# A change to a kernel

A Trainium2 kernel in raw Bass. Each change is traced through the code before it is run; then its result is given, and at the end why.

## The inputs

The reference program's inputs, by name, type and shape:

~~~text
x: float32 [64, 32, 256]
cond_2048: float32 [64, 256]
L0_cond_ada_w: float32 [256, 1536]
L0_cond_ada_b: float32 [1536]
L0_cond_qkv_w: float32 [256, 6144]
L0_cond_qkv_b: float32 [6144]
L0_cond_out_w: float32 [2048, 256]
L0_cond_out_b: float32 [256]
L0_cond_ffn_w1: float32 [256, 1024]
L0_cond_ffn_b1: float32 [1024]
L0_cond_ffn_w2: float32 [1024, 256]
L0_cond_ffn_b2: float32 [256]
L1_cond_W_ih: float32 [256, 768]
L1_cond_W_hh: float32 [256, 768]
L1_cond_b_ih: float32 [768]
L1_cond_b_hh: float32 [768]
L2_cond_rms_weight: float32 [256]
L2_cond_Wk: float32 [256, 256]
L2_cond_Wo: float32 [256, 256]
L2_cond_ln_gamma: float32 [256]
L2_cond_ln_beta: float32 [256]
L3_cond_coupling: float32 [256, 256]
L3_cond_bias: float32 [256]
~~~

## The kernel

This version passes the check below. Parts that the changes do not touch are left out, as marked.

~~~python
import numpy as np
import concourse.bass as bass
from concourse import mybir
F32 = mybir.dt.float32
F32R = mybir.dt.float32r
BF16 = mybir.dt.bfloat16
ACT = mybir.ActivationFunctionType
ALU = mybir.AluOpType
AX = mybir.AxisListType
P = 128
B, T, D = 64, 32, 256
KC = D // P
TOK = B * T
NG = 4
GT = TOK // NG
GB = B // NG
NT = GT // P
BT = P // T
HEADS, DH = 16, 128
NU = 4
HU = HEADS // NU
INNER = HEADS * DH
MLP = 4 * D
MC = MLP // P
NBLK, BLK = 8, T // 8
DT, EPSILON, ALPHA, BETA, CLAMP = 0.01, 0.08, 0.7, 0.8, 20.0
LN_EPS = 1e-6
A_P = EPSILON * DT / 2
WARM_GRU, WARM_RK = 32, 20
VEC = {}
_at = 0
for _name, _n in (("ada_b", 12), ("qkv_b", 48), ("out_b", 2), ("ffn_b1", 8), ("ffn_b2", 2), ("b_ih", 6),
                  ("b_hh", 6), ("rms_w", 2), ("ln_gamma", 2), ("ln_beta", 2), ("l3_bias", 2)):
    VEC[_name] = _at
    _at += _n
NVEC = _at
SHIFT1, SCALE1, GATE1, SHIFT2, SCALE2, GATE2 = range(6)
SOFT = ("max", "sub", "sum", "recip", "norm", "tr0", "tr1", "tr2", "tr3")
GATE = ("gate0", "add0", "gate1", "add1")
GRU_DVE = ("pre_r", "pre_z", "r_bias", "n_base", "z_h", "r_hn", "pre_n", "zc_n", "h")
GRU_ACT = ("r", "z", "zc", "n")
GRU_PE = ("r", "z", "hn")
RK_ACT = ("tanh", "square")
RK_DVE = ("Z1", "w1", "B1", "e2", "q2",
          "Z2", "w2", "B2", "e3", "q3",
          "Z3", "w3", "R", "S2", "B3", "e4", "q4",
          "Z4", "S3", "w4", "B4", "S4", "p_raw", "p", "e1", "q_raw", "q")
RK_POOL = ("Ea", "M1", "Eb", "M2", "R1", "R1t", "S1", "M3")
def at(step, events, name):
    return step * len(events) + events.index(name) + 1
def build(nc, xT, cond, ada_w, qkv_w, out_w, ffn_w1, ffn_w2, w_ih, w_hh, wk, wo, coup, vecs, out):
    from contextlib import ExitStack
    ctx = ExitStack()
    base = (nc.sbuf_base + 127) // 128 * 128
    end = nc.sbuf_usable_end
    KB = 1024
    def place(name, shape, dtype, offset):
        size = (int(np.prod(shape[1:])) * (2 if dtype == BF16 else 4) + 31) // 32 * 32
        assert offset + size <= end, (name, offset + size, end)
        return nc.alloc_sbuf_tensor_at(name, shape, dtype, offset=offset), offset + size
    def row(at_, *tiles):
        made = []
        for name, shape, dtype in tiles:
            t, at_ = place(name, shape, dtype, at_)
            made.append(t)
        return (*made, at_)
    with ctx:
        x_all, ada, vec, cnd, ones, eps_t, gb, idle, perm = row(
            base, ("x_all", [P, KC, TOK], F32), ("ada", [P, 12, B], F32), ("vec", [P, NVEC], F32),
            ("cnd", [P, KC, B], F32), ("ones", [P, P], F32),
            ("eps_t", [P, 8], F32), ("gb", [P, 8], F32), ("idle", [P, P], BF16))
# ... lines 72 to 87 left out
        assert f_w <= a_w
        (xtb, xorig, fc, fsq, frs, gel, ysc, ih_raw, hh, ih_hi, ih_lo, wk_sb, wo_sb, cp, f_end) = row(
            a_w, ("xtb", [P, KC, T, B], F32), ("xorig", [P, KC, TOK], F32), ("fc", [P, KC, GT], F32),
            ("fsq", [P, KC, GT], F32), ("frs", [P, GT], F32), ("gel", [P, 2, GT], F32), ("ysc", [P, GT], F32),
            ("ih_raw", [P, KC, 3 * D], F32), ("hh", [P, KC, 3 * D], F32),
            ("ih_hi", [P, KC, 3 * D], F32R), ("ih_lo", [P, KC, 3 * D], F32R),
            ("wk_sb", [P, KC, D], F32), ("wo_sb", [P, KC, D], F32), ("cp", [P, KC, D], F32))
        (gi, y_hi, y_lo, ht, ar, az, rg, zg, zcg, ng, rb, nb, zh, rn, pn, zn, bhn, g_end) = row(
            perm, ("gi", [P, 6, T, B], F32), ("y_hi", [P, KC, TOK], F32R), ("y_lo", [P, KC, TOK], F32R),
            ("ht", [P, KC, B], F32), *[(n, [P, KC, B], F32) for n in (
                "ar", "az", "rg", "zg", "zcg", "ng", "rb", "nb", "zh", "rn", "pn", "zn", "bhn")])
        (yt, h_all, g_all, d_all, blk, keys, keys2, wqr, s_rs, s_sc, s_at, s_mx, s_wb, att, l_end) = row(
            perm, ("yt", [P, KC, T, B], F32), ("h_all", [P, KC, T, B], F32), ("g_all", [P, KC, T, B], F32),
            ("d_all", [P, KC, T + 1, B], F32),
            ("blk", [P, KC, NBLK, B], F32), ("keys", [P, KC, NBLK * B], F32), ("keys2", [P, KC, NBLK * B], F32),
            ("wqr", [P, KC, P], F32), ("s_rs", [P, NBLK * B], F32), ("s_sc", [P, NBLK, B], F32),
            ("s_at", [P, NBLK, B], F32), ("s_mx", [P, 2, B], F32), ("s_wb", [P, NBLK, B], F32),
            ("att", [P, KC, B], F32))
        assert g_end <= a_w and l_end <= a_w
        RKN = ("q", "th", "qsq", "w", "Bk", "Z", "e_a", "e_b", "e_c", "e_d", "M", "Mt", "Ea", "Eb", "R1", "R",
               "R1t", "S1", "S2", "S3", "S4", "pr", "p", "k_a", "k_b", "third", "qraw", "q2", "q3", "q4")
        rk = {}
        off = a_w + 16 * KB
        for n in RKN:
            rk[n], off = place("rk_" + n, [P, KC, B], F32, off)
        assert off <= a_w + 32 * KB
        ps = ctx.enter_context(nc.psum_tensor("ps", [P, 8, 512], F32))
        PJ = (0, 1)
        SB = 2
        OB = (3, 4)
        YB = (5, 6)
        TB = 7
        def sem(name):
            return ctx.enter_context(nc.semaphore(name))
# ... lines 122 to 128 left out
        proj_done, act_evac, dve_evac, scores_done, soft, exp_done = (sem(n) for n in (
            "proj_done", "act_evac", "dve_evac", "scores_done", "soft", "exp_done"))
        pv_done, ohi_done, olo_done, out_done, gate_done = (sem(n) for n in (
            "pv_done", "ohi_done", "olo_done", "out_done", "gate_done"))
        l2_pe, l2_dve, l2_act, l2_pool, m_hi_s, m_lo_s, fw_hi, fw_lo = (sem(n) for n in (
            "l2_pe", "l2_dve", "l2_act", "l2_pool", "m_hi_s", "m_lo_s", "fw_hi", "fw_lo"))
        up_done, gel_done, glo_done, down_done, fgate, ffn_out = (sem(n) for n in (
            "up_done", "gel_done", "glo_done", "down_done", "fgate", "ffn_out"))
        iw_hi, iw_lo, y_split, gi_mm, gi_act = (sem(n) for n in (
            "iw_hi", "iw_lo", "y_split", "gi_mm", "gi_act"))
        h0, gru_pe, gru_act, gru_dve, gru_out = (sem(n) for n in ("h0", "gru_pe", "gru_act", "gru_dve", "gru_out"))
        p_pe, p_dve, p_act, p_pool = (sem(n) for n in ("p_pe", "p_dve", "p_act", "p_pool"))
        rk_pe, rk_act, rk_dve, rk_pool, rk_mt, rk_out, rk0, stored = (sem(n) for n in (
            "rk_pe", "rk_act", "rk_dve", "rk_pool", "rk_mt", "rk_out", "rk0", "stored"))
        def col(name, i):
            return vec[:, VEC[name] + i:VEC[name] + i + 1]
        def ada_rows(which, g, c=None):
            lo = 2 * which
            bs = bass.ds(g * GB, GB) if not isinstance(g, int) else slice(g * GB, g * GB + GB)
            if c is not None:
                return ada[:, lo + c, bs].unsqueeze(2).to_broadcast([P, GB, T])
            return ada[:, lo:lo + 2, bs].unsqueeze(3).to_broadcast([P, KC, GB, T])
        def group(tile, g, c=None):
            ts = bass.ds(g * GT, GT) if not isinstance(g, int) else slice(g * GT, g * GT + GT)
            return tile[:, :, ts] if c is None else tile[:, c, ts]
        def by_batch(ap):
            return ap.rearrange("p (b t) -> p b t", t=T)
        counts_from_one = {"pe": (pv_done, out_done, down_done, gi_mm),
                           "act": (gel_done, gi_act),
                           "dve": (olo_done, gate_done, glo_done, fgate, gru_dve, rk_dve),
                           "pool": (ffn_out, gru_out, rk_out)}
        def start_counts(engine, name):
            for s in counts_from_one[name]:
                engine.sem_inc(s, 1)
        block = ctx.enter_context(nc.Block())
        @block.sync
        def _(sp):
            sp.dma_start(vec[:, :], vecs).then_inc(ld_v, 16)
            sp.dma_start(cnd[:, :, :], cond).then_inc(ld_v, 16)
            sp.dma_start(x_all[:, :, 0:GT], xT[:, :, 0:GT]).then_inc(ld_x0, 16)
            sp.dma_start(ada_sb[:, :, :], ada_w).then_inc(ld_ada, 16)
            sp.dma_start(BD[:, 0:12, :].rearrange("p a b -> p (a b)"), qkv_w[0, :, 0, :]).then_inc(ld_w[0], 16)
            sp.dma_start(stage[:, :, :].rearrange("p a b -> p (a b)"), qkv_w[0, :, 1, :]).then_inc(ld_w[1], 16)
            sp.dma_start(x_all[:, :, GT:TOK], xT[:, :, GT:TOK]).then_inc(ld_x, 16)
            n = 0
            for u in range(1, NU + 1):
                for kc in range(KC if u < NU else 0):
                    if n == 0:
                        sp.wait_ge(w_rdy, 2)
                    else:
                        sp.wait_ge(pool_w, 2 * n)
                    sp.dma_start(stage[:, :, :].rearrange("p a b -> p (a b)"),
                                 qkv_w[u, :, kc, :]).then_inc(ld_stage, 16)
                    n += 1
                sp.wait_ge(pool_w, 2 * n)
                sp.dma_start(stage[:, 0:2, :].rearrange("p a b -> p (a b)"),
                             out_w[:, HU * (u - 1) * D:HU * u * D]).then_inc(ld_stage, 16)
                n += 1
            sp.wait_ge(proj_done, 12 * NU * NG)
            sp.dma_start(f1_raw[:, :, :], ffn_w1).then_inc(ld_ffn, 16)
            sp.dma_start(f2_raw[:, :, :], ffn_w2).then_inc(ld_ffn, 16)
            sp.wait_ge(gate_done, 1 + len(GATE) * NG)
            sp.wait_ge(out_done, 1 + HEADS * NG)
            sp.dma_start(xorig[:, :, :], xT).then_inc(ld_late, 16)
            sp.dma_start(ih_raw[:, :, :], w_ih).then_inc(ld_late, 16)
            sp.dma_start(hh[:, :, :], w_hh).then_inc(ld_late, 16)
            sp.dma_start(wk_sb[:, :, :], wk).then_inc(ld_late, 16)
            sp.dma_start(wo_sb[:, :, :], wo).then_inc(ld_late, 16)
            sp.dma_start(cp[:, :, :], coup).then_inc(ld_late, 16)
            for i in range(4):
                sp.wait_ge(rk_out, 1 + 8 * (i + 1))
                sp.dma_start(out[:, :, 8 * i:8 * i + 8, :], xtb[:, :, 8 * i:8 * i + 8, :]).then_inc(stored, 16)
            sp.wait_ge(stored, 64)
        @block.tensor
        def _(pe):
            start_counts(pe, "pe")
            def three(out_, pairs, first=True, last=True):
                n = 3 * len(pairs)
                i = 0
                for lh, ll, rh, rl in pairs:
                    for lhsT, rhs in ((lh, rh), (ll, rh), (lh, rl)):
                        r = pe.matmul(out_, lhsT, rhs, start=first and i == 0, stop=last and i == n - 1)
                        i += 1
                return r
            def stat(src, s):
                for c in range(KC):
                    r = pe.matmul(ps[:, TB, :], ones[:, :], src[c], start=c == 0, stop=c == KC - 1)
                r.then_inc(s, 1)
            def ln_mean(g):
                if not isinstance(g, int) or g:
                    pe.wait_ge(ln_act, 2 * g)
                    pe.wait_ge(ld_x, 16)
                else:
                    pe.wait_ge(ld_x0, 16)
                stat([group(x_all, g, c) for c in range(KC)], ln_pe)
            def ln_var(g):
                pe.wait_ge(ln_act, 2 * g + 1)
                stat([sq[:, c, :] for c in range(KC)], ln_pe)
            def proj(n, ng, u, piece):
# ... lines 228 to 235 left out
                if p >= 2 or not (isinstance(n, int) and n == 0):
                    pe.wait_ge(act_evac if p % 2 == 0 else dve_evac, 6 * n + p // 2)
                o = ps[:, PJ[p % 2], :]
                if kind == "v":
# ... lines 240 to 247 left out
            def scores(n, h):
                pe.wait_ge(act_evac, 6 * n + h + 1)
                pe.wait_ge(dve_evac, 6 * n + h + 1)
                if h == 0 and not (isinstance(n, int) and n == 0):
                    pe.wait_ge(soft, len(SOFT) * (n - 1) + 2)
                for i in range(NT):
                    for j in range(BT):
                        t = slice(i * P + j * T, i * P + j * T + T)
                        r = pe.matmul(ps[j * T:j * T + T, SB, (i * HU + h) * T:(i * HU + h) * T + T],
                                      qk[:, 0, h % 2, t], qk[:, 1, h % 2, t], start=True, stop=True)
                r.then_inc(scores_done, 1)
            def pv(U, h):
                if h == 0:
                    pe.wait_ge(soft, len(SOFT) * (U + 1))
                    pe.wait_ge(act_evac, 6 * (U + 1))
                    pe.wait_ge(dve_evac, 6 * (U + 1))
                pe.wait_ge(olo_done, 1 + 4 * U + max(h - 1, 0))
                for i in range(NT):
                    r = pe.matmul(ps[:, OB[h % 2], i * P:i * P + P], V[:, i, h * DH:h * DH + DH],
                                  BD[:, i * HU + h, :], start=True, stop=True)
                r.then_inc(pv_done, 1)
            def head_sum(U, u, h, g):
                pe.wait_ge(olo_done, 1 + 4 * U + h + 1)
                if h == 0:
                    pe.wait_ge(pool_w, 6 * (u + 1) if u < 3 else 20)
                    if u == 0:
                        pe.wait_ge(gate_done, 1 + len(GATE) * g)
                k = HU * u + h
                for c in range(KC):
                    cs = slice(c * P, c * P + P)
                    r = three(ps[:, YB[c], :], [(wo_hi[:, k, cs], wo_lo[:, k, cs], o_hi[:, h % 2, :], o_lo[:, h % 2, :])],
                              first=k == 0, last=k == HEADS - 1)
                r.then_inc(out_done, 1)
# ... lines 281 to 290 left out
            FIRST = [("q", 0), ("k", 0), ("q", 1), ("k", 1), ("S", 0), ("q", 2), ("k", 2), ("S", 1), ("q", 3), ("k", 3),
                     ("S", 2), ("v", 0), ("S", 3), ("v", 1), ("v", 2), ("v", 3)]
            STEP = [("q", 0), ("k", 0), ("q", 1), ("k", 1), ("S", 0), ("q", 2), ("k", 2), ("S", 1), ("PV", 0), ("q", 3),
# ... lines 294 to 311 left out
            def attention(g, last):
                for u in range(NU):
                    U = NU * g + u
                    if not last and u == 0:
                        ln_mean(g + 1)
                    if not last and u == 1:
                        ln_var(g + 1)
                    run(STEP, U, u, g, not (last and u == NU - 1))
# ... lines 320 to 322 left out
            def l2_mean(g):
                if not isinstance(g, int) or g:
                    pe.wait_ge(l2_act, 2 * g)
                else:
                    pe.wait_ge(gate_done, 1 + len(GATE) * NG)
                    pe.wait_ge(ln_act, 2 * NG)
                stat([group(x_all, g, c) for c in range(KC)], l2_pe)
            def l2_var(g):
                pe.wait_ge(l2_act, 2 * g + 1)
                stat([fsq[:, c, :] for c in range(KC)], l2_pe)
# ... lines 333 to 358 left out
            def keep_warm(n):
                for _ in range(n):
                    pe.matmul(ps[:, TB, 0:P], idle[:, :], idle[:, :], start=True, stop=True)
            def input_gates(j, m):
                if m == 0:
                    pe.wait_ge(y_split, 2 * j + 2)
                pe.wait_ge(gi_act, 1 + 6 * j + max(m - 1, 0))
                ms = slice(m * P, m * P + P)
                js = slice(0, GT) if isinstance(j, int) and j == 0 else bass.ds(GT * j, GT)
                three(ps[:, PJ[m % 2], :], [(ih_hi[:, c, ms], ih_lo[:, c, ms], y_hi[:, c, js], y_lo[:, c, js])
                                            for c in range(KC)]).then_inc(gi_mm, 1)
# ... lines 370 to 417 left out
            with pe.Fori(0, T) as t:
                for k in range(4):
                    pe.wait_ge(rk_act, 8 * t + 2 * k + 1)
                    for c in range(KC):
                        for kk in range(KC):
                            r = pe.matmul(ps[:, SB if k % 2 == 0 else OB[0], c * B:c * B + B], cp[:, kk, c * P:c * P + P],
                                          rk["th"][:, kk, :], start=kk == 0, stop=kk == KC - 1)
                    r.then_inc(rk_pe, 1)
                    keep_warm(WARM_RK)
        @block.scalar
        def _(act):
            start_counts(act, "act")
            def ln_square(g):
                act.wait_ge(ln_dve, 2 * g + 1)
                if not isinstance(g, int) or g:
                    act.wait_ge(ln_pe, 2 * g)
                act.activation(sq[:, :, :], xc[:, :, :], ACT.Square).then_inc(ln_act, 1)
            def ln_sqrt(g):
                act.wait_ge(ln_pe, 2 * g + 2)
                if not isinstance(g, int) or g:
                    act.wait_ge(ln_pool, 3 * g)
                act.activation(rs[:, :], ps[:, TB, :], ACT.Sqrt, bias=eps_t[:, 0:1]).then_inc(ln_act, 1)
            def high(g):
                act.wait_ge(ln_pool, 3 * g + 3)
                if not isinstance(g, int) or g:
                    act.wait_ge(proj_done, 48 * g)
                act.activation(x_hi[:, :, :], xc[:, :, :], ACT.Copy).then_inc(x1_hi, 1)
            def query(n, u, h):
                act.wait_ge(proj_done, 12 * n + 2 * h + 1)
                if h >= 2 or not (isinstance(n, int) and n == 0):
                    act.wait_ge(scores_done, 4 * n + h - 1)
                else:
                    act.wait_ge(ada_mm, 1)
                act.activation(qk[:, 0, h % 2, :], ps[:, PJ[0], :], ACT.Identity,
                               bias=col("qkv_b", HU * u + h)).then_inc(act_evac, 1)
            def value(n, i):
                act.wait_ge(proj_done, 12 * n + 8 + i + 1)
                if not (isinstance(n, int) and n == 0):
                    act.wait_ge(pv_done, 1 + 4 * n)
                act.activation(V[:, i, :], ps[:, PJ[0], :], ACT.Copy).then_inc(act_evac, 1)
            def exp(U):
                act.wait_ge(soft, len(SOFT) * U + 2)
                act.activation(Pr[:, :, :], Pr[:, :, :], ACT.Exp, scale=DH ** -0.5).then_inc(exp_done, 1)
            def out_high(U, u, h):
                act.wait_ge(pv_done, 1 + 4 * U + h + 1)
                act.wait_ge(out_done, 1 + 4 * U + max(h - 1, 0))
                act.activation(o_hi[:, h % 2, :], ps[:, OB[h % 2], :], ACT.Identity,
                               bias=col("qkv_b", 2 * HEADS + HU * u + h)).then_inc(ohi_done, 1)
# ... lines 466 to 477 left out
            def attention(g, last):
                for u in range(NU):
                    U = NU * g + u
# ... lines 481 to 506 left out
            def l2_square(g):
                act.wait_ge(l2_dve, 2 * g + 1)
                if not isinstance(g, int) or g:
                    act.wait_ge(l2_pe, 2 * g)
                act.activation(fsq[:, :, :], fc[:, :, :], ACT.Square).then_inc(l2_act, 1)
            def l2_sqrt(g):
                act.wait_ge(l2_pe, 2 * g + 2)
                if not isinstance(g, int) or g:
                    act.wait_ge(l2_pool, 3 * g)
                act.activation(frs[:, :], ps[:, TB, :], ACT.Sqrt, bias=eps_t[:, 0:1]).then_inc(l2_act, 1)
            def m_high(g):
                act.wait_ge(l2_pool, 3 * g + 3)
                if not isinstance(g, int) or g:
                    act.wait_ge(up_done, MC * g)
                act.activation(m_hi[:, :, :], fc[:, :, :], ACT.Copy).then_inc(m_hi_s, 1)
            def ffn(g, last):
                for m in range(MC):
                    act.wait_ge(up_done, MC * g + m + 1)
                    act.wait_ge(glo_done, 1 + MC * g + max(m - 1, 0))
                    act.activation(gel[:, m % 2, :], ps[:, PJ[m % 2], :], ACT.Gelu,
                                   bias=col("ffn_b1", m)).then_inc(gel_done, 1)
# ... lines 528 to 548 left out
            def gates_out(j, m):
                act.wait_ge(gi_mm, 1 + 6 * j + m + 1)
                ts = slice(0, 8) if isinstance(j, int) and j == 0 else bass.ds(8 * j, 8)
                act.activation(gi[:, m, ts, :].rearrange("p t b -> p (t b)"), ps[:, PJ[m % 2], :],
                               ACT.Identity, bias=gb[:, m:m + 1]).then_inc(gi_act, 1)
            for m in range(6):
                gates_out(0, m)
            def recur(t, j, s_, last):
                def wait_dve(name):
                    act.wait_ge(gru_dve, 1 + at(t, GRU_DVE, name))
                wait_dve("pre_r")
                act.activation(rg[:, :, :], ar[:, :, :], ACT.Sigmoid).then_inc(gru_act, 1)
                wait_dve("pre_z")
                act.activation(zg[:, :, :], az[:, :, :], ACT.Sigmoid).then_inc(gru_act, 1)
                act.activation(zcg[:, :, :], az[:, :, :], ACT.Sigmoid, scale=-1.0).then_inc(gru_act, 1)
                wait_dve("pre_n")
                act.activation(ng[:, :, :], pn[:, :, :], ACT.Tanh).then_inc(gru_act, 1)
                if not last and s_ >= 2:
                    gates_out(j + 1, s_ - 2)
# ... lines 568 to 580 left out
                act.wait_ge(p_dve, 19 + 3 * j)
                if j:
                    act.wait_ge(p_pe, 4 + 2 * j)
                act.activation(fsq[:, :, :], fc[:, :, :], ACT.Square).then_inc(p_act, 1)
                act.wait_ge(p_pe, 6 + 2 * j)
                act.activation(frs[:, :], ps[:, TB, :], ACT.Sqrt, bias=eps_t[:, 0:1]).then_inc(p_act, 1)
            act.activation(gb[:, 7:8], gb[:, 0:1], ACT.Tanh)
            act.wait_ge(rk0, 2)
            with act.Fori(0, T) as t:
                for k in range(4):
                    qk_ = rk[("q", "q2", "q3", "q4")[k]]
                    if k:
                        act.wait_ge(rk_dve, 1 + at(t, RK_DVE, ("q2", "q3", "q4")[k - 1]))
                    else:
                        act.wait_ge(rk_dve, 1 + len(RK_DVE) * t)
                    act.activation(rk["th"][:, :, :], qk_[:, :, :], ACT.Tanh).then_inc(rk_act, 1)
                    act.activation(rk["qsq"][:, :, :], qk_[:, :, :], ACT.Square).then_inc(rk_act, 1)
        @block.vector
        def _(dve):
            start_counts(dve, "dve")
            dve.memset(idle[:, :], 0.0)
            dve.memset(ones[:, :], 1.0 / D)
            dve.memset(eps_t[:, :], LN_EPS).then_inc(consts, 1)
            def ln_center(g):
                dve.wait_ge(ln_pe, 2 * g + 1)
                if not isinstance(g, int) or g:
                    dve.wait_ge(x1_lo, g)
                dve.tensor_tensor(xc[:, :, :], group(x_all, g),
                                  ps[:, TB, :].unsqueeze(1).to_broadcast([P, KC, GT]), ALU.subtract).then_inc(ln_dve, 1)
            def ln_recip(g):
                dve.wait_ge(ln_act, 2 * g + 2)
                dve.reciprocal(rs[:, :], rs[:, :]).then_inc(ln_dve, 1)
            def low(g):
                dve.wait_ge(x1_hi, g + 1)
                dve.tensor_tensor(x_lo[:, :, :], xc[:, :, :], x_hi[:, :, :].bitcast(F32), ALU.subtract).then_inc(x1_lo, 1)
            def key(n, u, h):
                dve.wait_ge(proj_done, 12 * n + 2 * h + 2)
                if h >= 2 or not (isinstance(n, int) and n == 0):
                    dve.wait_ge(scores_done, 4 * n + h - 1)
                dve.tensor_scalar(qk[:, 1, h % 2, :], ps[:, PJ[1], :], col("qkv_b", HEADS + HU * u + h), None,
                                  ALU.add).then_inc(dve_evac, 1)
            def value(n, i):
                dve.wait_ge(proj_done, 12 * n + 8 + i + 1)
                if not (isinstance(n, int) and n == 0):
                    dve.wait_ge(pv_done, 1 + 4 * n)
                dve.tensor_copy(V[:, i, :], ps[:, PJ[1], :]).then_inc(dve_evac, 1)
            def out_low(U, u, h):
                dve.wait_ge(ohi_done, 4 * U + h + 1)
                dve.scalar_tensor_tensor(o_lo[:, h % 2, :], ps[:, OB[h % 2], :], col("qkv_b", 2 * HEADS + HU * u + h),
                                         o_hi[:, h % 2, :].bitcast(F32), ALU.add, ALU.subtract).then_inc(olo_done, 1)
            def soft_wait(U, name):
                dve.wait_ge(soft, at(U, SOFT, name))
            S = ps[:, SB, :].rearrange("p (a s) -> p a s", s=T)
            whole = [P, NT * HU, T]
            def soft_a(U):
                dve.wait_ge(scores_done, 4 * U + 4)
                dve.reduce_max(mx[:, :], S, axis=AX.X).then_inc(soft, 1)
                soft_wait(U, "max")
                dve.tensor_tensor(Pr[:, :, :], S, mx[:, :].unsqueeze(2).to_broadcast(whole), ALU.subtract).then_inc(soft, 1)
            def soft_b(U):
                dve.wait_ge(exp_done, U + 1)
                dve.reduce_sum(sm[:, :], Pr[:, :, :], axis=AX.X).then_inc(soft, 1)
                soft_wait(U, "sum")
                dve.reciprocal(sm[:, :], sm[:, :]).then_inc(soft, 1)
                soft_wait(U, "recip")
                dve.tensor_tensor(Pr[:, :, :], Pr[:, :, :], sm[:, :].unsqueeze(2).to_broadcast(whole), ALU.mult).then_inc(soft, 1)
            def soft_c(U):
                soft_wait(U, "norm")
                dve.wait_ge(pv_done, 1 + 4 * U)
                for j in range(BT):
                    js = slice(j * T, j * T + T)
                    dve.transpose(BD[js, :, js], Pr[js, :, :]).then_inc(soft, 1)
            def gate(g):
                scratch = Pr[:, :, :].rearrange("p a s -> p (a s)")
                dve.wait_ge(out_done, 1 + 16 * g + 16)
                for c in range(KC):
                    if c:
                        dve.wait_ge(gate_done, 1 + at(g, GATE, "add0"))
                    dve.scalar_tensor_tensor(by_batch(scratch), by_batch(ps[:, YB[c], :]), col("out_b", c),
                                             ada_rows(GATE1, g, c), ALU.add, ALU.mult).then_inc(gate_done, 1)
                    dve.wait_ge(gate_done, 1 + at(g, GATE, f"gate{c}"))
                    dve.tensor_tensor(group(x_all, g, c), group(x_all, g, c), scratch, ALU.add).then_inc(gate_done, 1)
            ln_center(0)
            dve.wait_ge(ld_v, 32)
# ... lines 665 to 671 left out
            for kc, src in enumerate((BD[:, 0:12, :].rearrange("p a b -> p (a b)"),
                                      stage[:, :, :].rearrange("p a b -> p (a b)"))):
                dve.wait_ge(w_hi0, kc + 1)
                dve.tensor_tensor(W_lo[:, 0, kc, :, :].rearrange("p a b -> p (a b)"), src,
                                  W_hi[:, 0, kc, :, :].rearrange("p a b -> p (a b)").bitcast(F32),
                                  ALU.subtract).then_inc(w_rdy, 1)
            dve.wait_ge(w_rdy, 1)
            dve.memset(BD[:, :, :], 0.0).then_inc(ada_dn, 1)
# ... lines 680 to 685 left out
            def attention(g, last):
                for u in range(NU):
                    U = NU * g + u
# ... lines 689 to 719 left out
            def l2_center(g):
                dve.wait_ge(l2_pe, 2 * g + 1)
                if not isinstance(g, int) or g:
                    dve.wait_ge(m_lo_s, g)
                dve.tensor_tensor(fc[:, :, :], group(x_all, g),
                                  ps[:, TB, :].unsqueeze(1).to_broadcast([P, KC, GT]), ALU.subtract).then_inc(l2_dve, 1)
            def l2_recip(g):
                dve.wait_ge(l2_act, 2 * g + 2)
                dve.reciprocal(frs[:, :], frs[:, :]).then_inc(l2_dve, 1)
            def m_low(g):
                dve.wait_ge(m_hi_s, g + 1)
                dve.tensor_tensor(m_lo[:, :, :], fc[:, :, :], m_hi[:, :, :].bitcast(F32), ALU.subtract).then_inc(m_lo_s, 1)
            def ffn(g, last):
                for m in range(MC):
                    dve.wait_ge(gel_done, 1 + 2 * (MC * g + m) + 2)
                    dve.tensor_tensor(g_lo[:, m, :], gel[:, m % 2, :], g_hi[:, m, :].bitcast(F32),
                                      ALU.subtract).then_inc(glo_done, 1)
                    if m == 1 and not last:
                        l2_center(g + 1)
# ... lines 739 to 742 left out
                for c in range(KC):
                    dve.wait_ge(down_done, 1 + KC * g + c + 1)
                    dve.wait_ge(ffn_out, 1 + 4 * g + 2 * c)
                    dve.scalar_tensor_tensor(by_batch(ysc[:, :]), by_batch(ps[:, YB[c], :]), col("ffn_b2", c),
                                             ada_rows(GATE2, g, c), ALU.add, ALU.mult).then_inc(fgate, 1)
            l2_center(0)
            l2_recip(0)
            dve.wait_ge(fw_hi, 1)
            dve.tensor_tensor(f1_lo[:, :, :], f1_raw[:, :, :], f1_hi[:, :, :].bitcast(F32), ALU.subtract).then_inc(fw_lo, 1)
            dve.wait_ge(fw_hi, 2)
            dve.tensor_tensor(f2_lo[:, :, :], f2_raw[:, :, :], f2_hi[:, :, :].bitcast(F32), ALU.subtract).then_inc(fw_lo, 1)
            m_low(0)
            with dve.Fori(0, NG - 1) as g:
                ffn(g, False)
            ffn(NG - 1, True)
            dve.wait_ge(iw_hi, 1)
            dve.tensor_tensor(ih_lo[:, :, :], ih_raw[:, :, :], ih_hi[:, :, :].bitcast(F32), ALU.subtract).then_inc(iw_lo, 1)
            dve.wait_ge(down_done, 1 + KC * NG)
            dve.wait_ge(glo_done, 1 + MC * NG)
# ... lines 762 to 766 left out
            def recur(t):
                def half(bank):
                    return ps[:, bank, 0:KC * B].rearrange("p (c b) -> p c b", b=B)
                def gates(part):
                    return gi[:, KC * part:KC * part + KC, bass.ds(t, 1), :].rearrange("p c t b -> p c (t b)")
                def mine(name):
                    dve.wait_ge(gru_dve, 1 + at(t, GRU_DVE, name))
                dve.wait_ge(gru_pe, at(t, GRU_PE, "r"))
                dve.tensor_tensor(ar[:, :, :], half(SB), gates(0), ALU.add).then_inc(gru_dve, 1)
                dve.wait_ge(gru_pe, at(t, GRU_PE, "z"))
                dve.tensor_tensor(az[:, :, :], half(OB[0]), gates(1), ALU.add).then_inc(gru_dve, 1)
                dve.wait_ge(gru_act, at(t, GRU_ACT, "r"))
                dve.tensor_tensor(rb[:, :, :], rg[:, :, :], bhn[:, :, :], ALU.mult).then_inc(gru_dve, 1)
                mine("r_bias")
                dve.tensor_tensor(nb[:, :, :], rb[:, :, :], gates(2), ALU.add).then_inc(gru_dve, 1)
                dve.wait_ge(gru_act, at(t, GRU_ACT, "z"))
                dve.tensor_tensor(zh[:, :, :], zg[:, :, :], ht[:, :, :], ALU.mult).then_inc(gru_dve, 1)
                dve.wait_ge(gru_pe, at(t, GRU_PE, "hn"))
                dve.tensor_tensor(rn[:, :, :], half(OB[1]), rg[:, :, :], ALU.mult).then_inc(gru_dve, 1)
                mine("r_hn")
                dve.tensor_tensor(pn[:, :, :], rn[:, :, :], nb[:, :, :], ALU.add).then_inc(gru_dve, 1)
                dve.wait_ge(gru_act, at(t, GRU_ACT, "n"))
                dve.tensor_tensor(zn[:, :, :], ng[:, :, :], zcg[:, :, :], ALU.mult).then_inc(gru_dve, 1)
                dve.wait_ge(gru_out, 1 + t)
                mine("zc_n")
                dve.tensor_tensor(ht[:, :, :], zn[:, :, :], zh[:, :, :], ALU.add).then_inc(gru_dve, 1)
            with dve.Fori(0, T // 8) as j:
                dve.wait_ge(gi_act, 1 + 6 * (j + 1))
                for s_ in range(8):
                    recur(8 * j + s_)
            dve.wait_ge(gru_out, 1 + T)
            dve.wait_ge(gru_dve, 1 + len(GRU_DVE) * T)
            seq = [0]
            def step(r):
                seq[0] += 1
                r.then_inc(p_dve, 1)
            def done():
                dve.wait_ge(p_dve, seq[0])
# ... lines 805 to 847 left out
                dve.wait_ge(p_act, 5 + 2 * j)
                step(dve.reciprocal(frs[:, :], frs[:, :]))
                done()
                step(dve.tensor_tensor(yj, fc[:, :, :], frs[:, :].unsqueeze(1).to_broadcast([P, KC, GT]), ALU.mult))
            dve.tensor_copy(rk["q"][:, :, :], cnd[:, :, :])
            dve.wait_ge(p_pool, 20)
            dve.tensor_tensor(rk["e_a"][:, :, :], d_all[:, :, 0, :], cnd[:, :, :], ALU.subtract).then_inc(rk0, 2)
            dve.wait_ge(rk0, 2)
            r_ = {n: rk[n][:, :, :] for n in rk}
            STT = dve.scalar_tensor_tensor
            with dve.Fori(0, T) as t:
                def mine(name):
                    dve.wait_ge(rk_dve, 1 + at(t, RK_DVE, name))
                def pool(name):
                    dve.wait_ge(rk_pool, at(t, RK_POOL, name))
                def sq_done(k):
                    dve.wait_ge(rk_act, 8 * t + 2 * k + 2)
                def a_of(k):
                    return ps[:, SB if k % 2 == 0 else OB[0], 0:KC * B].rearrange("p (c b) -> p c b", b=B)
                def inc(r):
                    r.then_inc(rk_dve, 1)
                M, Ad = ALU.mult, ALU.add
                names = ("q", "q2", "q3", "q4")
                es = ("e_a", "e_b", "e_c", "e_d")
                coef = (DT / 2, DT / 2, DT)
                for k in range(3):
                    ck, pk = coef[k], coef[k] * EPSILON
                    if k:
                        mine(f"e{k + 1}")
                    else:
                        dve.wait_ge(rk_dve, 1 + len(RK_DVE) * t)
                    inc(STT(r_["Z"], r_[es[k]], ck, r_["q"], M, Ad))
                    sq_done(k)
                    inc(STT(r_["w"], r_["qsq"], -3.0, r_[names[k]], Ad, M))
                    if k == 2:
                        pool("R1t")
                        inc(STT(r_["R"], r_["q3"], 2 / 3, r_["R1t"], M, Ad))
                        pool("S1")
                        inc(STT(r_["S2"], r_["e_c"], -2.0, r_["S1"], M, Ad))
                    mine(f"w{k + 1}")
                    inc(STT(r_["Bk"], r_["w"], -ck / 3, r_["Z"], M, Ad))
                    pool(f"M{k + 1}")
                    inc(STT(r_[es[k + 1]], r_[names[k]], -pk, r_["M"], M, Ad))
                    dve.wait_ge(rk_pe, 4 * t + k + 1)
                    mine(f"B{k + 1}")
                    inc(STT(r_[names[k + 1]], a_of(k), ck, r_["Bk"], M, Ad))
                c4 = DT / 6
                mine("e4")
                inc(STT(r_["Z"], r_["e_d"], c4, r_["R"], M, Ad))
                inc(STT(r_["S3"], r_["e_d"], -(1 - A_P * BETA), r_["S2"], M, Ad))
                sq_done(3)
                inc(STT(r_["w"], r_["qsq"], -3.0 - 1 / c4, r_["q4"], Ad, M))
                mine("w4")
                inc(STT(r_["Bk"], r_["w"], -c4 / 3, r_["Z"], M, Ad))
                mine("S3")
                inc(STT(r_["S4"], r_["q4"], A_P, r_["S3"], M, Ad))
                mine("S4")
                inc(STT(r_["pr"], r_["S4"], 1 / 3, h_all[:, :, bass.ds(t, 1), :].rearrange("p c t b -> p c (t b)"), M, Ad))
                mine("p_raw")
                inc(dve.tensor_scalar(r_["p"], r_["pr"], CLAMP, -CLAMP, ALU.min, ALU.max))
                mine("p")
                pool("M3")
                inc(dve.tensor_tensor(r_["e_a"], d_all[:, :, bass.ds(t + 1, 1), :].rearrange("p c t b -> p c (t b)"),
                                      r_["p"], ALU.subtract))
                dve.wait_ge(rk_pe, 4 * t + 4)
                mine("B4")
                inc(STT(r_["qraw"], a_of(3), c4, r_["Bk"], M, Ad))
                mine("q_raw")
                dve.wait_ge(rk_out, 1 + t)
                inc(dve.tensor_scalar(r_["q"], r_["qraw"], CLAMP, -CLAMP, ALU.min, ALU.max))
        @block.gpsimd
        def _(pool):
            start_counts(pool, "pool")
            TT, TS = pool.tensor_tensor, pool.tensor_scalar
            def modulate(buf, factors, which_scale, which_shift, g, s_dve, s_pool):
                pool.wait_ge(s_dve, 2 * g + 2)
                TT(buf[:, :, :], buf[:, :, :], factors[:, :].unsqueeze(1).to_broadcast([P, KC, GT]), ALU.mult).then_inc(s_pool, 1)
                pool.wait_ge(s_pool, 3 * g + 1)
                b4 = buf[:, :, :].rearrange("p c (b t) -> p c b t", t=T)
                for i, (which, op) in enumerate(((which_scale, ALU.mult), (which_shift, ALU.add))):
                    for c in range(KC):
                        r = TT(b4[:, c], b4[:, c], ada_rows(which, g, c), op)
                    r.then_inc(s_pool, 1)
                    if i == 0:
                        pool.wait_ge(s_pool, 3 * g + 2)
# ... lines 933 to 935 left out
            def split(hi, lo, src):
                nonlocal n
                pool.wait_ge(ld_stage, 16 * (n + 1))
                TS(hi, src, 1.0, 0.0, ALU.mult, ALU.add).then_inc(pool_w, 1)
                pool.wait_ge(pool_w, 2 * n + 1)
                TT(lo, src, hi.bitcast(F32), ALU.subtract).then_inc(pool_w, 1)
                n += 1
            flat = stage[:, :, :].rearrange("p a b -> p (a b)")
# ... lines 944 to 952 left out
            def finish(g):
                for c in range(KC):
                    pool.wait_ge(fgate, 1 + KC * g + c + 1)
                    TT(ysc[:, :], ysc[:, :], group(x_all, g, c), ALU.add).then_inc(ffn_out, 1)
                    if c == 0:
                        pool.wait_ge(ld_late, 96)
                    pool.wait_ge(ffn_out, 1 + 4 * g + 2 * c + 1)
                    dst = xtb[:, c, :, bass.ds(g * GB, GB)] if not isinstance(g, int) else xtb[:, c, :, g * GB:g * GB + GB]
                    TT(dst.rearrange("p t b -> p b t"), by_batch(ysc[:, :]), by_batch(group(xorig, g, c)),
                       ALU.add).then_inc(ffn_out, 1)
            modulate(fc, frs, SCALE2, SHIFT2, 0, l2_dve, l2_pool)
            with pool.Fori(0, NG - 1) as g:
# ... lines 965 to 967 left out
            def split_inputs(j):
                t8, at8 = (slice(0, 8), slice(0, GT)) if isinstance(j, int) else (bass.ds(8 * j, 8), bass.ds(GT * j, GT))
                for c in range(KC):
                    r = pool.tensor_copy(y_hi[:, c, at8], xtb[:, c, t8, :].rearrange("p t b -> p (t b)"))
                r.then_inc(y_split, 1)
                pool.wait_ge(y_split, 2 * j + 1)
                TT(y_lo[:, :, at8], xtb[:, :, t8, :].rearrange("p c t b -> p c (t b)"), y_hi[:, :, at8].bitcast(F32),
                   ALU.subtract).then_inc(y_split, 1)
            def keep_state(t):
                pool.wait_ge(gru_dve, 1 + len(GRU_DVE) * t + len(GRU_DVE))
                xt = xtb[:, :, bass.ds(t, 1), :].rearrange("p c t b -> p c (t b)") if not isinstance(t, int) else xtb[:, :, t, :]
                TT(xt, xt, ht[:, :, :], ALU.add).then_inc(gru_out, 1)
            pool.wait_ge(ffn_out, 1 + 4 * NG)
            pool.wait_ge(down_done, 1 + KC * NG)
            split_inputs(0)
            with pool.Fori(0, NG - 1) as j:
                for s_ in range(8):
                    keep_state(8 * j + s_)
                    if s_ == 0:
                        split_inputs(j + 1)
            for s_ in range(8):
                keep_state(8 * (NG - 1) + s_)
            pool.wait_ge(gru_out, 1 + T)
            pool.memset(d_all[:, :, T, :], 0.0)
            for name, value in (("k_a", -A_P * BETA), ("k_b", -2 * A_P * BETA), ("third", 1 / 3)):
                pool.memset(rk[name][:, :, :], value)
            for j in range(4):
                js = slice(8 * j, 8 * j + 8)
                pool.wait_ge(p_dve, 21 + 3 * j)
                def flatc(tile, c):
                    return tile[:, c, js, :].rearrange("p t b -> p (t b)")
                for c in range(KC):
                    r = TS(flatc(yt, c), flatc(yt, c), col("ln_gamma", c), col("ln_beta", c), ALU.mult, ALU.add)
                r.then_inc(p_pool, 1)
                pool.wait_ge(p_pool, 5 * j + 1)
                TT(xtb[:, :, js, :].rearrange("p c t b -> p c (t b)"), xtb[:, :, js, :].rearrange("p c t b -> p c (t b)"),
                   yt[:, :, js, :].rearrange("p c t b -> p c (t b)"), ALU.add).then_inc(p_pool, 1)
                pool.wait_ge(p_pool, 5 * j + 2)
                for c in range(KC):
                    r = TS(flatc(d_all, c), flatc(xtb, c), 1.0, col("l3_bias", c), ALU.mult, ALU.add)
                r.then_inc(p_pool, 1)
                pool.wait_ge(p_pool, 5 * j + 3)
                for c in range(KC):
                    TS(flatc(g_all, c), flatc(d_all, c), A_P * BETA, -A_P * ALPHA, ALU.mult, ALU.add)
                    r = TS(flatc(h_all, c), flatc(d_all, c), 1 - A_P * BETA / 3, A_P * ALPHA / 3, ALU.mult, ALU.add)
                r.then_inc(p_pool, 2)
            pool.wait_ge(rk0, 2)
            pool.wait_ge(p_pool, 20)
            r_ = {n: rk[n][:, :, :] for n in rk}
            with pool.Fori(0, T) as t:
                gt = g_all[:, :, bass.ds(t, 1), :].rearrange("p c t b -> p c (t b)")
                def dve_(name):
                    pool.wait_ge(rk_dve, 1 + at(t, RK_DVE, name))
                def mine(name):
                    pool.wait_ge(rk_pool, at(t, RK_POOL, name))
                def linear(k, e, E):
                    TT(r_["Mt"], r_[e], r_["k_a" if E == "Ea" else "k_b"], ALU.mult).then_inc(rk_mt, 1)
                    pool.wait_ge(rk_mt, 3 * t + k + 1)
                    TT(r_["M"], r_["Mt"], r_[E], ALU.add).then_inc(rk_pool, 1)
                pool.wait_ge(rk_dve, 1 + len(RK_DVE) * t)
                TT(r_["Ea"], r_["e_a"], gt, ALU.add).then_inc(rk_pool, 1)
                mine("Ea")
                linear(0, "e_a", "Ea")
                TT(r_["Eb"], r_["Ea"], gt, ALU.add).then_inc(rk_pool, 1)
                dve_("e2")
                linear(1, "e_b", "Ea")
                dve_("q2")
                TT(r_["R1"], r_["q2"], r_["q"], ALU.subtract).then_inc(rk_pool, 1)
                mine("R1")
                TT(r_["R1t"], r_["R1"], r_["third"], ALU.mult).then_inc(rk_pool, 1)
                TT(r_["S1"], r_["e_a"], r_["e_b"], ALU.subtract).then_inc(rk_pool, 1)
                dve_("e3")
                mine("Eb")
                linear(2, "e_c", "Eb")
                xt = xtb[:, :, bass.ds(t, 1), :].rearrange("p c t b -> p c (t b)")
                pool.wait_ge(rk_dve, 1 + len(RK_DVE) * t + len(RK_DVE))
                TT(xt, xt, r_["q"], ALU.add).then_inc(rk_out, 1)
def _features(a):
    a = np.asarray(a)
    return np.moveaxis(a.reshape(-1, P, *a.shape[1:]), 0, 1)
def kernel(**inputs):
    import concourse.bacc as bacc
    from concourse.bass_utils import run_bass_kernel_spmd
    a = {k: np.asarray(v) for k, v in inputs.items()}
    qkv = a["L0_cond_qkv_w"].reshape(KC, P, 3, NU, HU * DH)
    arrays = {
        "xT": _features(a["x"].reshape(TOK, D).T),
        "cond": _features(a["cond_2048"].T),
# ... lines 1056 to 1071 left out
    args = [nc.dram_tensor(k, v.shape, mybir.dt.from_np(v.dtype), kind="ExternalInput").ap() for k, v in arrays.items()]
    out = nc.dram_tensor("out", (P, KC, T, B), F32, kind="ExternalOutput").ap()
# ... lines 1074 to 1078 left out
~~~

## The check

Each version is built for the chip and then run in the instruction-level simulator with its race detector on. The run must end, and the outputs must be finite and agree with the reference within bounds. A version can fail by a data race, a semaphore race, a deadlock, NaN or inf, wrong values, a read of memory that it has not written, or a refusal by the build. The simulator fills memory that was never written with NaN and refuses most reads of bytes that still belong to an earlier tile.

## Change 1, to the kernel above

~~~diff
--- before.py
+++ after.py
@@ -41,11 +41,12 @@
 GRU_ACT = ("r", "z", "zc", "n")
 GRU_PE = ("r", "z", "hn")
 RK_ACT = ("tanh", "square")
-RK_DVE = ("Z1", "w1", "B1", "e2", "q2",
-          "Z2", "w2", "B2", "e3", "q3",
-          "Z3", "w3", "R", "S2", "B3", "e4", "q4",
-          "Z4", "S3", "w4", "B4", "S4", "p_raw", "p", "e1", "q_raw", "q")
-RK_POOL = ("Ea", "M1", "Eb", "M2", "R1", "R1t", "S1", "M3")
+RK_DVE = ("Z1", "w1", "B1", "M1", "e2", "q2",
+          "Z2", "w2", "B2", "M2", "e3", "q3",
+          "Z3", "w3", "R", "S2", "B3", "M3", "e4", "q4",
+          "Z4", "S3", "w4", "B4", "S4", "p_raw", "q_raw", "q", "p", "e1")
+RK_POOL = ("Ea", "Eb", "rows", "R1", "R1t", "S1")
+RK_START = 3
 def at(step, events, name):
     return step * len(events) + events.index(name) + 1
 def build(nc, xT, cond, ada_w, qkv_w, out_w, ffn_w1, ffn_w2, w_ih, w_hh, wk, wo, coup, vecs, out):
@@ -97,15 +98,15 @@
             ("ht", [P, KC, B], F32), *[(n, [P, KC, B], F32) for n in (
                 "ar", "az", "rg", "zg", "zcg", "ng", "rb", "nb", "zh", "rn", "pn", "zn", "bhn")])
         (yt, h_all, g_all, d_all, blk, keys, keys2, wqr, s_rs, s_sc, s_at, s_mx, s_wb, att, l_end) = row(
-            perm, ("yt", [P, KC, T, B], F32), ("h_all", [P, KC, T, B], F32), ("g_all", [P, KC, T, B], F32),
+            perm, ("yt", [P, KC, T, B], F32), ("h_all", [P, KC, T, B], F32), ("g_all", [P, KC, T + 1, B], F32),
             ("d_all", [P, KC, T + 1, B], F32),
             ("blk", [P, KC, NBLK, B], F32), ("keys", [P, KC, NBLK * B], F32), ("keys2", [P, KC, NBLK * B], F32),
             ("wqr", [P, KC, P], F32), ("s_rs", [P, NBLK * B], F32), ("s_sc", [P, NBLK, B], F32),
             ("s_at", [P, NBLK, B], F32), ("s_mx", [P, 2, B], F32), ("s_wb", [P, NBLK, B], F32),
             ("att", [P, KC, B], F32))
         assert g_end <= a_w and l_end <= a_w
-        RKN = ("q", "th", "qsq", "w", "Bk", "Z", "e_a", "e_b", "e_c", "e_d", "M", "Mt", "Ea", "Eb", "R1", "R",
-               "R1t", "S1", "S2", "S3", "S4", "pr", "p", "k_a", "k_b", "third", "qraw", "q2", "q3", "q4")
+        RKN = ("q", "th", "qsq", "w", "Bk", "Z", "e_a", "e_b", "e_c", "e_d", "M", "Ea", "Eb", "R1", "R",
+               "R1t", "S1", "S2", "S3", "S4", "pr", "p", "third", "g_row", "h_row", "d_row", "qraw", "q2", "q3", "q4")
         rk = {}
         off = a_w + 16 * KB
         for n in RKN:
@@ -138,8 +139,8 @@
             "iw_hi", "iw_lo", "y_split", "gi_mm", "gi_act"))
         h0, gru_pe, gru_act, gru_dve, gru_out = (sem(n) for n in ("h0", "gru_pe", "gru_act", "gru_dve", "gru_out"))
         p_pe, p_dve, p_act, p_pool = (sem(n) for n in ("p_pe", "p_dve", "p_act", "p_pool"))
-        rk_pe, rk_act, rk_dve, rk_pool, rk_mt, rk_out, rk0, stored = (sem(n) for n in (
-            "rk_pe", "rk_act", "rk_dve", "rk_pool", "rk_mt", "rk_out", "rk0", "stored"))
+        rk_pe, rk_act, rk_dve, rk_pool, rk_out, rk0, stored = (sem(n) for n in (
+            "rk_pe", "rk_act", "rk_dve", "rk_pool", "rk_out", "rk0", "stored"))
         def col(name, i):
             return vec[:, VEC[name] + i:VEC[name] + i + 1]
         def ada_rows(which, g, c=None):
@@ -159,7 +160,7 @@
                            "pool": (ffn_out, gru_out, rk_out)}
         def start_counts(engine, name):
             for s in counts_from_one[name]:
-                engine.sem_inc(s, 1)
+                engine.sem_inc(s, RK_START if s is rk_dve else 1)
         block = ctx.enter_context(nc.Block())
         @block.sync
         def _(sp):
@@ -590,9 +591,9 @@
                 for k in range(4):
                     qk_ = rk[("q", "q2", "q3", "q4")[k]]
                     if k:
-                        act.wait_ge(rk_dve, 1 + at(t, RK_DVE, ("q2", "q3", "q4")[k - 1]))
+                        act.wait_ge(rk_dve, RK_START + at(t, RK_DVE, ("q2", "q3", "q4")[k - 1]))
                     else:
-                        act.wait_ge(rk_dve, 1 + len(RK_DVE) * t)
+                        act.wait_ge(rk_dve, RK_START + len(RK_DVE) * t - 2)
                     act.activation(rk["th"][:, :, :], qk_[:, :, :], ACT.Tanh).then_inc(rk_act, 1)
                     act.activation(rk["qsq"][:, :, :], qk_[:, :, :], ACT.Square).then_inc(rk_act, 1)
         @block.vector
@@ -857,9 +858,9 @@
             STT = dve.scalar_tensor_tensor
             with dve.Fori(0, T) as t:
                 def mine(name):
-                    dve.wait_ge(rk_dve, 1 + at(t, RK_DVE, name))
+                    dve.wait_ge(rk_dve, RK_START + at(t, RK_DVE, name))
                 def pool(name):
-                    dve.wait_ge(rk_pool, at(t, RK_POOL, name))
+                    dve.wait_ge(rk_pool, 1 + at(t, RK_POOL, name))
                 def sq_done(k):
                     dve.wait_ge(rk_act, 8 * t + 2 * k + 2)
                 def a_of(k):
@@ -875,7 +876,7 @@
                     if k:
                         mine(f"e{k + 1}")
                     else:
-                        dve.wait_ge(rk_dve, 1 + len(RK_DVE) * t)
+                        dve.wait_ge(rk_dve, RK_START + len(RK_DVE) * t)
                     inc(STT(r_["Z"], r_[es[k]], ck, r_["q"], M, Ad))
                     sq_done(k)
                     inc(STT(r_["w"], r_["qsq"], -3.0, r_[names[k]], Ad, M))
@@ -886,7 +887,9 @@
                         inc(STT(r_["S2"], r_["e_c"], -2.0, r_["S1"], M, Ad))
                     mine(f"w{k + 1}")
                     inc(STT(r_["Bk"], r_["w"], -ck / 3, r_["Z"], M, Ad))
-                    pool(f"M{k + 1}")
+                    pool("Ea" if k < 2 else "Eb")
+                    inc(STT(r_["M"], r_[es[k]], -pk * BETA, r_["Ea" if k < 2 else "Eb"], M, Ad))
+                    mine(f"M{k + 1}")
                     inc(STT(r_[es[k + 1]], r_[names[k]], -pk, r_["M"], M, Ad))
                     dve.wait_ge(rk_pe, 4 * t + k + 1)
                     mine(f"B{k + 1}")
@@ -902,19 +905,20 @@
                 mine("S3")
                 inc(STT(r_["S4"], r_["q4"], A_P, r_["S3"], M, Ad))
                 mine("S4")
-                inc(STT(r_["pr"], r_["S4"], 1 / 3, h_all[:, :, bass.ds(t, 1), :].rearrange("p c t b -> p c (t b)"), M, Ad))
-                mine("p_raw")
-                inc(dve.tensor_scalar(r_["p"], r_["pr"], CLAMP, -CLAMP, ALU.min, ALU.max))
-                mine("p")
-                pool("M3")
-                inc(dve.tensor_tensor(r_["e_a"], d_all[:, :, bass.ds(t + 1, 1), :].rearrange("p c t b -> p c (t b)"),
-                                      r_["p"], ALU.subtract))
+                pool("rows")
+                inc(STT(r_["pr"], r_["S4"], 1 / 3, r_["h_row"], M, Ad))
                 dve.wait_ge(rk_pe, 4 * t + 4)
                 mine("B4")
                 inc(STT(r_["qraw"], a_of(3), c4, r_["Bk"], M, Ad))
                 mine("q_raw")
                 dve.wait_ge(rk_out, 1 + t)
+                pool("R1")
                 inc(dve.tensor_scalar(r_["q"], r_["qraw"], CLAMP, -CLAMP, ALU.min, ALU.max))
+                mine("p_raw")
+                inc(dve.tensor_scalar(r_["p"], r_["pr"], CLAMP, -CLAMP, ALU.min, ALU.max))
+                mine("p")
+                pool("S1")
+                inc(dve.tensor_tensor(r_["e_a"], r_["d_row"], r_["p"], ALU.subtract))
         @block.gpsimd
         def _(pool):
             start_counts(pool, "pool")
@@ -989,8 +993,8 @@
                 keep_state(8 * (NG - 1) + s_)
             pool.wait_ge(gru_out, 1 + T)
             pool.memset(d_all[:, :, T, :], 0.0)
-            for name, value in (("k_a", -A_P * BETA), ("k_b", -2 * A_P * BETA), ("third", 1 / 3)):
-                pool.memset(rk[name][:, :, :], value)
+            pool.memset(g_all[:, :, T, :], 0.0)
+            pool.memset(rk["third"][:, :, :], 1 / 3)
             for j in range(4):
                 js = slice(8 * j, 8 * j + 8)
                 pool.wait_ge(p_dve, 21 + 3 * j)
@@ -1014,33 +1018,30 @@
             pool.wait_ge(rk0, 2)
             pool.wait_ge(p_pool, 20)
             r_ = {n: rk[n][:, :, :] for n in rk}
+            pool.tensor_copy(r_["g_row"], g_all[:, :, 0, :]).then_inc(rk_pool, 1)
             with pool.Fori(0, T) as t:
-                gt = g_all[:, :, bass.ds(t, 1), :].rearrange("p c t b -> p c (t b)")
+                def at_step(tile, i):
+                    return tile[:, :, bass.ds(i, 1), :].rearrange("p c t b -> p c (t b)")
                 def dve_(name):
-                    pool.wait_ge(rk_dve, 1 + at(t, RK_DVE, name))
+                    pool.wait_ge(rk_dve, RK_START + at(t, RK_DVE, name))
                 def mine(name):
-                    pool.wait_ge(rk_pool, at(t, RK_POOL, name))
-                def linear(k, e, E):
-                    TT(r_["Mt"], r_[e], r_["k_a" if E == "Ea" else "k_b"], ALU.mult).then_inc(rk_mt, 1)
-                    pool.wait_ge(rk_mt, 3 * t + k + 1)
-                    TT(r_["M"], r_["Mt"], r_[E], ALU.add).then_inc(rk_pool, 1)
-                pool.wait_ge(rk_dve, 1 + len(RK_DVE) * t)
-                TT(r_["Ea"], r_["e_a"], gt, ALU.add).then_inc(rk_pool, 1)
+                    pool.wait_ge(rk_pool, 1 + at(t, RK_POOL, name))
+                pool.wait_ge(rk_dve, RK_START + len(RK_DVE) * t)
+                pool.wait_ge(rk_pool, 1 + len(RK_POOL) * t)
+                TT(r_["Ea"], r_["e_a"], r_["g_row"], ALU.add).then_inc(rk_pool, 1)
                 mine("Ea")
-                linear(0, "e_a", "Ea")
-                TT(r_["Eb"], r_["Ea"], gt, ALU.add).then_inc(rk_pool, 1)
-                dve_("e2")
-                linear(1, "e_b", "Ea")
+                TT(r_["Eb"], r_["Ea"], r_["g_row"], ALU.add).then_inc(rk_pool, 1)
+                mine("Eb")
+                pool.tensor_copy(r_["h_row"], at_step(h_all, t))
+                pool.tensor_copy(r_["d_row"], at_step(d_all, t + 1))
+                pool.tensor_copy(r_["g_row"], at_step(g_all, t + 1)).then_inc(rk_pool, 1)
                 dve_("q2")
                 TT(r_["R1"], r_["q2"], r_["q"], ALU.subtract).then_inc(rk_pool, 1)
                 mine("R1")
                 TT(r_["R1t"], r_["R1"], r_["third"], ALU.mult).then_inc(rk_pool, 1)
                 TT(r_["S1"], r_["e_a"], r_["e_b"], ALU.subtract).then_inc(rk_pool, 1)
-                dve_("e3")
-                mine("Eb")
-                linear(2, "e_c", "Eb")
                 xt = xtb[:, :, bass.ds(t, 1), :].rearrange("p c t b -> p c (t b)")
-                pool.wait_ge(rk_dve, 1 + len(RK_DVE) * t + len(RK_DVE))
+                dve_("q")
                 TT(xt, xt, r_["q"], ALU.add).then_inc(rk_out, 1)
 def _features(a):
     a = np.asarray(a)
~~~

### Trace

1. Hunks in order.
- RK_DVE is reordered, gains M1 to M3, and moves `q_raw, q` ahead of `p, e1`. RK_POOL becomes six names. RK_START = 3.
- `g_all` grows to T + 1 rows.
- RKN drops Mt, k_a, k_b and adds g_row, h_row, d_row.
- Semaphore `rk_mt` is removed, and `start_counts` adds 3 to `rk_dve`.
- Scalar waits on `rk_dve` are rebased, and its k = 0 wait is 2 lower than a whole step.
- Vector computes M itself, reads h_row and d_row, and writes q before p and e_a.
- Pool memsets `g_all[:, :, T, :]`, preloads g_row, copies three rows per step, loses `linear`, and adds q to xtb after `dve_("q")`.

2. Event counts. RK_DVE has 6 + 6 + 8 + 10 = 30 names. The Vector body issues Z, w, B, M, e, q for k = 0 and 1, then Z, w, R, S2, B, M, e, q for k = 2. After that come Z, S3, w, B, S4, pr, qraw, q, p, e_a. The order agrees with the tuple name by name, and each instruction increments once. RK_POOL has Ea, Eb, rows, R1, R1t, S1, so 6 increments a step after one from the preload.

3. The Scalar k = 0 wait. `RK_START + len(RK_DVE) * t - 2` is 1 at t = 0, 31 at t = 1 and 931 at t = 31. Event q has position 28, so q of step 0 brings `rk_dve` to 3 + 28 = 31, and q of step 30 gives 3 + 900 + 28 = 931. At t = 0 the wait is met by the starting 3, and the real gate is `act.wait_ge(rk0, 2)`. That comes from the e_a subtraction, issued behind the copy into q and a `p_pool` wait on the strictly in-order Vector queue. The name and the number match on every trip.

4. Does Scalar's earlier start overwrite something still in use? Tanh of step t + 1 writes th. The last reader of th is the k = 3 matmul group, and q_raw waits `rk_pe` 4t + 4 before q is issued. Square writes qsq, last read by w4, which `mine("w4")` closes before B4. PE at k = 0 writes bank SB, whose last Vector read was q4; Scalar's fourth pass waited for q4. Bank OB[0] is next written at k = 1 of step t + 1, behind q2, long after q_raw. Warm-up matmuls use bank TB. No bank is shared at a bad time.

5. Writing q earlier. Readers of q in step t are Scalar's two activations (`sq_done(0)`), Vector's Z1, w1 and e2, and Pool's R1. Z1 and w1 precede B1 and e2, and `mine("e2")` comes at k = 1. R1 is now closed by `pool("R1")`, value 1 + 6t + 4. Pool's output addition of step t - 1 is closed by `dve.wait_ge(rk_out, 1 + t)`: at t = 0 the starting 1 meets it, at t = 31 it needs 31 additions. The new addition waits `dve_("q")` = 3 + 30t + 28 and increments `rk_out` once, so the sync engine's thresholds 9, 17, 25, 33 still hold.

6. M on Vector. `STT(r_["M"], r_[es[k]], -pk * BETA, Ea or Eb)`: pk is DT/2·EPSILON = A_P for k = 0 and 1, and 2·A_P for k = 2. These are the old k_a and k_b factors, and Ea, Ea, Eb are the old partners. Reads of e_b and e_c follow `mine("e2")` and `mine("e3")`; e_a follows the full wait 3 + 30t. M is rewritten only after its reader e_{k+1} has been waited for. At k = 2 `pool("R1t")` and `pool("S1")` have passed and `pool("Eb")` is lower. The arithmetic is unchanged.

7. Removed Pool waits `dve_("e2")` and `dve_("e3")`. S1 still reads e_b, written by e2 at position 5. Pool holds `dve_("q2")`, position 6, and Vector's queue is strict FIFO, so e2 is covered. Nothing left on Pool reads e_c. Before e2 of step t + 1 rewrites e_b, S1 of step t is closed by `pool("S1")`.

8. The row buffers. g_row is first written by the preload after `p_pool` 20 (four blocks of 5), counting `rk_pool` to 1. Ea waits `1 + len(RK_POOL) * t`: 1 at t = 0, 7 at t = 1, 187 at t = 31. This also separates it from the previous rows copy. Overwriting g_row follows `mine("Ea")` and `mine("Eb")`, so both readers are complete.

9. h_row and d_row have no increment of their own. Could "rows" arrive while they are in flight? The Trainium skill's GPSIMD page says each core begins the next Pool instruction when it finishes its share, and completion needs all eight cores. Thus the third copy completing implies every core finished its shares of the first two. The same page warns about reading another core's partitions; here every operand uses the same 128 partitions lane for lane. Vector waits `pool("rows")`, 1 + 6t + 3, before reading h_row, and e1 reads d_row later. Overwriting either in step t + 1 follows Pool's wait for 3 + 30(t + 1), which includes p_raw and e1.

10. e_a, p, pr. e1 overwrites e_a after `mine("p")` and `pool("S1")`; S1 is the last Pool reader, and Ea completed earlier. Vector's Z1 and M1 completed long before. p reads pr after `mine("p_raw")`. Scalar does not touch e_a, so its early start is harmless. Ea and Eb are rewritten only after the full step wait.

11. Last trip, t = 31: row t + 1 = 32. d_all already had 33 rows with row 32 zeroed; g_all now has 33, and the memset fills row 32. The later `p_pool` increments and Pool's wait for 20 stand between that memset and the copy. No unwritten row is read.

12. Space and overlays. g_all is 2·33·64·4 = 16896 bytes, 512 more. The left row ends at perm + 16 + 16 + 16.5 + 16.5 KiB, plus 4 + 4 + 4 + 1 + 2 + 2 + 2 + 0.5 + 2 + 0.5 KiB, = 87 KiB. The GRU row is 48 + 16 + 16 + 14·0.5 = 87 KiB as well. As `g_end <= a_w` passed, `l_end` does too. RKN still has 30 entries, 15 KiB of 16.

13. Does memsetting g_all row 32 damage live GRU data? Its halves lie at 40 KiB (in gi) and 48.25 KiB (in y_hi). Pool waits `gru_out` 1 + T first, hence all Vector gate reads, and gi was evacuated from the matmuls that read y_hi. blk through s_rs still fall inside y_lo; s_sc onward falls on GRU temporaries, and Vector waits for `gru_out` and `gru_dve` totals. The attention scratch lines are left out and are not judged.

14. Deadlock and legality. Pool needs q2 before R1, and q2 needs only Ea, tanh and the matmul. Vector needs rows, R1, S1, none of which waits on a later Vector event; Pool's addition waits q, which needs only earlier additions. The copies are fp32 SBUF on Pool, with shape [P, 2, 64] on both sides; no Pool operand is in PSUM. No printed use of `rk_mt`, k_a or k_b remains.

15. Weighing. No fault was found. The riskiest new access is the early q write with Scalar released two events before the step ends; `pool("R1")`, `dve.wait_ge(rk_out, 1 + t)` and the `rk_pe` wait before q_raw close it. The forecast is that the version passes.

Verdict before the run: it passes the check (chance of passing: 92 in 100).

### Result

The version passed the check.

## Why change 1 passed

A near version failed with a data race:

~~~text
RaceCondition: Single-core race (core 0)
READ(rk_g_row_154) without proper synchronization with prior op WRITE(rk_g_row_154) which is Pool instruction #165, but this READ is only synchronized with Pool instructions through #164.
Prior Instruction I-6163 :  PL TensorCopy wait:S[p_pool]>=20 out=[dt.float32@rk_g_row_154_set:[[128, 128], [1, 128]]] in=[dt.float32@g_all_119_set:[[4224, 128], [2112, 2], [1, 64]]] 
Current Instruction I-6174 :  PL TensorTensor wait:S[rk_dve]>=R[Pool_tmp_6171] out=[dt.float32@rk_Ea_142_set:[[128, 128], [1, 128]]] in=[dt.float32@rk_e_a_137_set:[[128, 128], [1, 128]], dt.float32@rk_g_row_154_set:[[128, 128], [1, 128]]] op=AluOpType.add  update:S[rk_pool]++1
~~~

From that version to this one:

~~~diff
--- before.py
+++ after.py
@@ -861,5 +861,5 @@
                     dve.wait_ge(rk_dve, RK_START + at(t, RK_DVE, name))
                 def pool(name):
-                    dve.wait_ge(rk_pool, at(t, RK_POOL, name))
+                    dve.wait_ge(rk_pool, 1 + at(t, RK_POOL, name))
                 def sq_done(k):
                     dve.wait_ge(rk_act, 8 * t + 2 * k + 2)
@@ -1019,5 +1019,5 @@
             pool.wait_ge(p_pool, 20)
             r_ = {n: rk[n][:, :, :] for n in rk}
-            pool.tensor_copy(r_["g_row"], g_all[:, :, 0, :])
+            pool.tensor_copy(r_["g_row"], g_all[:, :, 0, :]).then_inc(rk_pool, 1)
             with pool.Fori(0, T) as t:
                 def at_step(tile, i):
@@ -1026,9 +1026,11 @@
                     pool.wait_ge(rk_dve, RK_START + at(t, RK_DVE, name))
                 def mine(name):
-                    pool.wait_ge(rk_pool, at(t, RK_POOL, name))
+                    pool.wait_ge(rk_pool, 1 + at(t, RK_POOL, name))
                 pool.wait_ge(rk_dve, RK_START + len(RK_DVE) * t)
+                pool.wait_ge(rk_pool, 1 + len(RK_POOL) * t)
                 TT(r_["Ea"], r_["e_a"], r_["g_row"], ALU.add).then_inc(rk_pool, 1)
                 mine("Ea")
                 TT(r_["Eb"], r_["Ea"], r_["g_row"], ALU.add).then_inc(rk_pool, 1)
+                mine("Eb")
                 pool.tensor_copy(r_["h_row"], at_step(h_all, t))
                 pool.tensor_copy(r_["d_row"], at_step(d_all, t + 1))
~~~

The easiest place to break is `g_row`. Pool fills it before the loop and reads it as the first operation of step 0. The preload now carries `.then_inc(rk_pool, 1)`, and `pool.wait_ge(rk_pool, 1 + len(RK_POOL) * t)` stands before Ea: 1 at t = 0, 7 at t = 1, 187 at t = 31.

The near version had neither. Its message names exactly this pair: the write I-6163, Pool instruction #165, and the read I-6174, which waits only on `rk_dve` and is synchronized through #164. The rule comes from the message: program order on Pool does not count as synchronization.

The extra increment would let every old `rk_pool` threshold pass one event early, so both `pool(name)` and `mine(name)` gained `1 +`. `mine("Eb")` protects the other direction, since Eb must finish reading `g_row` before it is overwritten by the `g_all` row t + 1. That second pair in the near version was not run, because the checker stopped at the first.

From t = 1 on, the full-step `rk_dve` wait follows Vector's `pool("S1")` of the step before, so the deciding case is t = 0. The early `q` write is held by `pool("R1")`, `rk_pe` at 4t + 4 and `rk_out` at 1 + t.

On a chip. No chip run of this version is shown, and a pass in the simulator leaves that open.

The trace in hindsight. The forecast was right. Step 8 decided it: the preload's increment, the waits 1, 7 and 187, and `mine("Ea")` with `mine("Eb")` before the overwrite. Step 15 named the `q` write as riskiest, whereas the near run broke at `g_row`.

Step 14 is false twice. "q2 needs only Ea, tanh and the matmul": it also needs Square, through `sq_done(0)`, w1 and B1. "q, which needs only earlier additions": it also needs `pool("R1")`, q_raw and `rk_pe` 4t + 4. Neither omission creates a cycle.

Step 5 lists the readers of q too shortly: Z2 and Z3 also read `r_["q"]`, since the Z line takes it for every k. They are closed before q is written, because Z2 and Z3 come ahead of w2 and w3 in the count and `mine("w2")` and `mine("w3")` wait past them.

The other counts hold on recount: 30 and 6 events, q at 28, 931, 87 KiB for both rows. Step 13 left the attention scratch lines unjudged; the pass raises no simulator fault there.

To carry over. When a Pool buffer is preloaded before a loop and refreshed inside it, check that the preload is covered by its own increment or a later Pool compute instruction's and that the first read waits for it, or that an explicit drain stands between them; that, if an increment was added, every threshold on that semaphore moves by the same amount; and that a wait or an explicit drain covers the last reader before the refresh.
